# A change to a kernel

A Trainium2 kernel in raw Bass for eight cores. Each change is traced through the code before it is run; then its result is given, and at the end why.

## The reference

~~~python
import numpy as np
import jax
import jax.numpy as jnp
def _softmax(x, axis=-1):
    return jax.nn.softmax(x, axis=axis)
def _gelu(x):
    return jax.nn.gelu(x, approximate=True)
def _silu(x):
    return jax.nn.silu(x)
def _sigmoid(x):
    return jax.nn.sigmoid(x)
def _layernorm(x, axis=-1, eps=1e-05):
    m = jnp.mean(x, axis=axis, keepdims=True)
    v = jnp.var(x, axis=axis, keepdims=True)
    return (x - m) / jnp.sqrt(v + eps)
def _scatter_add(tgt, idx, src, axis=0):
    return tgt.at[idx].add(src)
def _segment_sum(src, seg, n):
    return jax.ops.segment_sum(src, seg, n)
kernel_name = 'mk_adj_resnorm_d1_adj_r2_dd10dc'
def setup_inputs(seed: int=0):
    np.random.seed(seed)
    _w = jnp.asarray
    def _rec_inputs():
        import jax
        import jax.numpy as jnp
        _gk = jax.random.key(seed)
        x = -0.0005207 + 1.001 * jax.random.normal(jax.random.fold_in(_gk, 1), (8192, 128), jnp.float32)
        _w = (1.0 + jnp.arange(8192, dtype=jnp.float32)) ** (-0.5)
        _w = _w / _w.mean()
        _pij = jnp.clip(0.00195312 * _w[:, None] * _w[None, :], 0.0, 1.0)
        _a = jax.random.uniform(jax.random.fold_in(_gk, 2), (8192, 8192)) < _pij
        _a = jnp.logical_or(_a, jnp.eye(8192, dtype=bool))
        _af = _a.astype(jnp.float32)
        _af = _af * jax.random.uniform(jax.random.fold_in(_gk, 3), (8192, 8192), jnp.float32, 0.05, 1)
        adj = _af
        return (x, adj)
    x, adj = _rec_inputs()
    def _L0_gnn_setup():
        import jax, jax.numpy as jnp
        import numpy as np
        ALPHA = 0.1
        N, F = (8192, 128)
        key = jax.random.key(seed)
        k1, k2, k3 = jax.random.split(key, 3)
        x = jax.random.normal(k1, (N, F), dtype=jnp.float32)
        adj = jax.random.uniform(k2, (N, N), dtype=jnp.float32)
        h = jax.random.normal(k3, (N, F), dtype=jnp.float32)
        return {'x': x, 'adj': adj, 'h': h}
    _L0_gnn_all = _L0_gnn_setup()
    _L0_gnn_in = {k: v for k, v in _L0_gnn_all.items() if k in ('h',)}
    del _L0_gnn_all
    return {'x': x, 'adj': adj, 'L0_gnn_h': _L0_gnn_in['h']}
def reference(x, adj, L0_gnn_h):
    import jax
    import jax.numpy as jnp
    def _L0_gnn_ref(x, adj, h):
        import jax, jax.numpy as jnp
        import numpy as np
        ALPHA = 0.1
        N, F = (8192, 128)
        return (1.0 - ALPHA) * (adj @ x) + ALPHA * h
    x = _layernorm(x + _L0_gnn_ref(x, adj, L0_gnn_h), axis=-1)
    return x
_drawn_inputs = setup_inputs
def setup_inputs(seed=0):
    import zlib
    import numpy as np
    out = dict(_drawn_inputs(seed))
    spreads = {}
    factors = {}
    for name, (base, spread) in spreads.items():
        noise = np.random.default_rng([zlib.crc32(name.encode()), seed]).standard_normal(out[name].shape)
        drawn = base * np.exp(spread * noise) if base else spread * noise
        out[name] = jnp.asarray(drawn.astype(out[name].dtype))
    for name, factor in factors.items():
        out[name] = (out[name] * factor).astype(out[name].dtype)
    return out
~~~

## The kernel

This version passes the check below.

~~~python
from contextlib import ExitStack
import numpy as np
import concourse.bass as bass
from concourse import mybir
from concourse.alu_op_type import AluOpType as ALU
CORES = 8
P = 128
N = 8192
F = 128
C = 4
W = C * P
G = N // W // CORES
T = N // W
KS = N // P
HALVES = 2
PART = C // HALVES
HALF = PART * P
ALPHA = 0.1
KEEP = 1.0 - ALPHA
EPS = 1e-5
RAW_COLUMNS, HEAD_COLUMNS, REST_COLUMNS = 16384, 6144, 6144
PAIRED = [1] * 3 + [2] * 14 + [1] * 14
FIRST = [2] * 5 + [1] * 8
SECOND = [1] * 12
TAIL = [1] * 4
LAST_BLOCKS = 2
ALL_ROWS = (0, C)
def pieces_of(groups):
    pieces, next_k = [], [0] * G
    for gs, sizes, rows in groups:
        for size in sizes:
            pieces.append((gs, next_k[gs[0]], size, rows))
            for g in gs:
                next_k[g] += size
    return pieces, next_k
PIECES, REACHED = pieces_of([((0,), [1], ALL_ROWS), ((1,), [1], ALL_ROWS), ((0, 1), PAIRED, ALL_ROWS), ((0,), FIRST, ALL_ROWS),
                             ((1,), SECOND + TAIL, ALL_ROWS)])
assert REACHED == [KS, KS - LAST_BLOCKS]
BULK = len(PIECES) - len(TAIL)
PIECES += [((1,), KS - LAST_BLOCKS, LAST_BLOCKS, (0, PART))]
PIECES += [((1,), k, 1, (PART, C)) for k in range(KS - LAST_BLOCKS, KS)]
END_OF_HALF = [len(PIECES) - LAST_BLOCKS - 1, len(PIECES) - 1]
LAST_OF = [max(n for n in range(BULK) if g in PIECES[n][0]) for g in range(G)]
def columns(piece):
    gs, _, blocks, (row, row_end) = piece
    return blocks * len(gs) * (row_end - row) * P
ENDS = np.cumsum([columns(piece) for piece in PIECES]).tolist()
LOADS = []
for n, (gs, k, _, _) in enumerate(PIECES):
    if 0 in gs and k % C == 0:
        LOADS.append(("x", k // C))
    LOADS.append(("adj", n))
AT = {load: i for i, load in enumerate(LOADS)}
def around(sizes, ring_columns):
    places, over, at = [], [], 0
    for size in sizes:
        if at + size > ring_columns:
            at = 0
        meets = [n for n, place in enumerate(places) if place.start < at + size and at < place.stop]
        over.append(max(meets, default=-1) + 1)
        places.append(slice(at, at + size))
        at += size
    return places, over
LOAD_SIZES = [C * F if what == "x" else columns(PIECES[i]) for what, i in LOADS]
PIECE_SIZES = [columns(piece) for piece in PIECES]
RAW_PLACE, RAW_NEEDS = around(LOAD_SIZES, RAW_COLUMNS)
HEAD_PLACE, HEAD_NEEDS = around(PIECE_SIZES, HEAD_COLUMNS)
REST_PLACE, REST_NEEDS = around(PIECE_SIZES, REST_COLUMNS)
assert max(HEAD_NEEDS + REST_NEEDS) <= END_OF_HALF[0]
COPY_AFTER, TURN_AFTER, VAR_AFTER, HALF_STD_AFTER, NEWTON_AFTER, NEWTON_STEPS = 4, 5, 7, 10, 10, 4
LOW_PARTS = [0, PART]
RESIDUAL_AT = [5 + 3 * g for g in range(G)]
SPLIT_AT = [at + 2 for at in RESIDUAL_AT]
LAY_AT = [at + 3 for at in SPLIT_AT]
def build(nc, x, adj, h, out):
    fp32, fp32r = mybir.dt.float32, mybir.dt.float32r
    ACT = mybir.ActivationFunctionType
    with ExitStack() as ctx:
        def sbuf(name, shape, dtype=fp32):
            return ctx.enter_context(nc.sbuf_tensor(name, shape, dtype))
        def psum(name):
            return ctx.enter_context(nc.psum_tensor(name, [P, W], fp32))
        def sem(name):
            return ctx.enter_context(nc.semaphore(name))
        raw = sbuf("raw", [P, RAW_COLUMNS])
        head = sbuf("head", [P, HEAD_COLUMNS], fp32r)
        rest = sbuf("rest", [P, REST_COLUMNS], fp32r)
        x_head = sbuf("x_head", [P, KS * F], fp32r)
        x_rest = sbuf("x_rest", [P, KS * F], fp32r)
        identity = sbuf("identity", [P, P])
        identity_r = sbuf("identity_r", [P, P], fp32r)
        residual = sbuf("residual", [P, G, C * F])
        residual_head = sbuf("residual_head", [P, G, C * F], fp32r)
        residual_rest = sbuf("residual_rest", [P, G, C * F], fp32r)
        y_t = sbuf("y_t", [P, W])
        last_t = sbuf("last_t", [P, W])
        centered = sbuf("centered", [P, C * F])
        normed = sbuf("normed", [P, G, C * F])
        stats = sbuf("stats", [P, G, C, 6])
        mean_var = sbuf("mean_var", [P, G, C, 2])
        minus_mean = sbuf("minus_mean", [P, G, C])
        eps_quarter = sbuf("eps_quarter", [P, 1])
        unused_root = sbuf("unused_root", [P, 1])
        half_std = sbuf("half_std", [P, G, C])
        inverse = sbuf("inverse", [P, G, C])
        ratio = sbuf("ratio", [P, G, C])
        std = sbuf("std", [P, G, C])
        rstd = sbuf("rstd", [P, G, C])
        acc = [psum(f"acc_{g}") for g in range(G)]
        tail = [psum(f"tail_{part}") for part in range(HALVES)]
        rows = [[psum(f"rows_{g}_{part}") for part in range(HALVES)] for g in range(G)]
        landed = {load: sem(f"{load[0]}_landed_{load[1]}") for load in LOADS}
        h_landed = sem("h_landed")
        head_ready = sem("head_ready")
        rest_ready = sem("rest_ready")
        piece_used = sem("piece_used")
        residual_steps = sem("residual_steps")
        residual_head_ready = sem("residual_head_ready")
        residual_rest_ready = sem("residual_rest_ready")
        y_t_ready = sem("y_t_ready")
        tail_ready = sem("tail_ready")
        last_t_ready = sem("last_t_ready")
        rows_ready = sem("rows_ready")
        stats_ready = sem("stats_ready")
        var_ready = sem("var_ready")
        minus_mean_ready = sem("minus_mean_ready")
        half_std_ready = sem("half_std_ready")
        centered_ready = sem("centered_ready")
        std_steps = sem("std_steps")
        rstd_ready = sem("rstd_ready")
        low_normed = [sem(f"low_normed_{g}") for g in range(G)]
        high_normed = [sem(f"high_normed_{g}") for g in range(G)]
        stored = sem("stored")
        zeroed = sem("zeroed")
        identity_ready = sem("identity_ready")
        identity_r_ready = sem("identity_r_ready")
        eps_ready = sem("eps_ready")
        block = ctx.enter_context(nc.Block())
        def raw_of(load):
            return raw[:, RAW_PLACE[AT[load]]]
        def head_of(load):
            what, i = load
            return x_head[:, i * C * F:(i + 1) * C * F] if what == "x" else head[:, HEAD_PLACE[i]]
        def rest_of(load):
            what, i = load
            return x_rest[:, i * C * F:(i + 1) * C * F] if what == "x" else rest[:, REST_PLACE[i]]
        def rows_of(g, c):
            return rows[g][c // PART][:, c % PART * F:(c % PART + 1) * F]
        @block.sync
        def _(sp):
            for load in LOADS:
                what, i = load
                if RAW_NEEDS[AT[load]]:
                    sp.wait_ge(rest_ready, RAW_NEEDS[AT[load]])
                if what == "x":
                    source = x[i]
                else:
                    source = adj[P * (ENDS[i] - columns(PIECES[i])):P * ENDS[i]].rearrange("(p w) -> p w", p=P)
                sp.dma_start(raw_of(load), source).then_inc(landed[load], 16)
                if load == ("adj", 3):
                    sp.dma_start(residual[:, :, :], h).then_inc(h_landed, 16)
            for g in range(G):
                if LOW_PARTS[g]:
                    sp.wait_ge(low_normed[g], 1)
                sp.wait_ge(high_normed[g], 1)
                sp.dma_start(out[:, g, :], normed[:, g, :]).then_inc(stored, 16)
            sp.wait_ge(stored, 16 * G)
        @block.gpsimd
        def _(pool):
            nc.gpsimd.memset(eps_quarter[:, :], EPS / 4).then_inc(eps_ready, 1)
            nc.gpsimd.memset(identity[:, :], 0.0).then_inc(zeroed, 1)
            pool.wait_ge(zeroed, 1)
            nc.gpsimd.affine_select(out=identity[:, :], in_=identity[:, :], compare_op=ALU.not_equal,
                                    fill=1.0, base=0, pattern=[[-1, P]],
                                    channel_multiplier=1).then_inc(identity_ready, 1)
        @block.scalar
        def _(act):
            def copy_acc(g):
                act.wait_ge(piece_used, LAST_OF[g] + 1)
                if g > 0:
                    act.wait_ge(rows_ready, HALVES * g)
                nc.scalar.activation(y_t[:, :], acc[g][:, :], ACT.Copy, scale=KEEP).then_inc(y_t_ready, 1)
            def make_half_std(g):
                act.wait_ge(var_ready, g + 1)
                nc.scalar.activation(half_std[:, g, :], mean_var[:, g, :, 1], ACT.Sqrt, scale=0.25,
                                     bias=eps_quarter[:, :]).then_inc(half_std_ready, 1)
            def center(g):
                act.wait_ge(minus_mean_ready, g + 1)
                if g > 0:
                    act.wait_ge(high_normed[g - 1], 1)
                for c in range(LOW_PARTS[g], C):
                    last = nc.scalar.activation(centered[:, c * F:(c + 1) * F], rows_of(g, c),
                                                ACT.Identity, bias=minus_mean[:, g, c:c + 1])
                last.then_inc(centered_ready, 1)
            def scale(g):
                act.wait_ge(centered_ready, g + 1)
                act.wait_ge(rstd_ready, g + 1)
                for c in range(LOW_PARTS[g], C):
                    last = nc.scalar.activation(normed[:, g, c * F:(c + 1) * F], centered[:, c * F:(c + 1) * F],
                                                ACT.Copy, scale=rstd[:, g, c:c + 1])
                last.then_inc(high_normed[g], 1)
            def split_residual(g):
                act.wait_ge(residual_steps, 2 * (g + 1))
                nc.scalar.copy(residual_head[:, g, :], residual[:, g, :]).then_inc(residual_head_ready, 1)
            act.wait_ge(eps_ready, 1)
            nc.scalar.activation(unused_root[:, :], eps_quarter[:, :], ACT.Sqrt)
            act.wait_ge(identity_ready, 1)
            nc.scalar.copy(identity_r[:, :], identity[:, :]).then_inc(identity_r_ready, 1)
            for load in LOADS:
                what, i = load
                if what == "adj":
                    for g in range(G):
                        if i == SPLIT_AT[g]:
                            split_residual(g)
                        if g < G - 1 and i == LAST_OF[g] + COPY_AFTER:
                            copy_acc(g)
                        if g < G - 1 and i == LAST_OF[g] + HALF_STD_AFTER:
                            make_half_std(g)
                act.wait_ge(landed[load], 16)
                if what == "adj" and HEAD_NEEDS[i]:
                    act.wait_ge(piece_used, HEAD_NEEDS[i])
                nc.scalar.copy(head_of(load), raw_of(load)).then_inc(head_ready, 1)
            copy_acc(G - 1)
            for g in range(G - 1):
                center(g)
            for g in range(G - 1):
                scale(g)
            make_half_std(G - 1)
            center(G - 1)
            scale(G - 1)
        @block.vector
        def _(dve):
            def make_residual(g):
                own = slice(g * C * F, (g + 1) * C * F)
                dve.wait_ge(h_landed, 16)
                dve.wait_ge(rest_ready, AT["x", g] + 1)
                nc.vector.scalar_tensor_tensor(out=residual[:, g, :], in0=residual[:, g, :], scalar=ALPHA,
                                               in1=x_rest[:, own].bitcast(fp32), op0=ALU.mult,
                                               op1=ALU.add).then_inc(residual_steps, 1)
                dve.wait_ge(residual_steps, 2 * g + 1)
                nc.vector.tensor_tensor(residual[:, g, :], residual[:, g, :], x_head[:, own].bitcast(fp32),
                                        ALU.add).then_inc(residual_steps, 1)
            def split_residual(g):
                dve.wait_ge(residual_head_ready, g + 1)
                nc.vector.tensor_tensor(residual_rest[:, g, :], residual[:, g, :],
                                        residual_head[:, g, :].bitcast(fp32),
                                        ALU.subtract).then_inc(residual_rest_ready, 1)
            def make_var(g):
                for c in range(C):
                    if c % PART == 0:
                        dve.wait_ge(rows_ready, HALVES * g + c // PART + 1)
                    nc.vector.bn_stats(stats[:, g, c, :], rows_of(g, c)).then_inc(stats_ready, 1)
                for c in range(C):
                    dve.wait_ge(stats_ready, C * g + c + 1)
                    last = nc.vector.bn_aggr(mean_var[:, g, c, :], stats[:, g, c, :])
                last.then_inc(var_ready, 1)
                dve.wait_ge(var_ready, g + 1)
                nc.vector.tensor_scalar(minus_mean[:, g, :], mean_var[:, g, :, 0], -1.0, None,
                                        ALU.mult).then_inc(minus_mean_ready, 1)
            def newton(g, step):
                if step == 0:
                    dve.wait_ge(half_std_ready, g + 1)
                    nc.vector.reciprocal(inverse[:, g, :], half_std[:, g, :]).then_inc(std_steps, 1)
                if step == 1:
                    dve.wait_ge(std_steps, 3 * g + 1)
                    nc.vector.scalar_tensor_tensor(out=ratio[:, g, :], in0=mean_var[:, g, :, 1], scalar=EPS,
                                                   in1=inverse[:, g, :], op0=ALU.add,
                                                   op1=ALU.mult).then_inc(std_steps, 1)
                if step == 2:
                    dve.wait_ge(std_steps, 3 * g + 2)
                    nc.vector.scalar_tensor_tensor(out=std[:, g, :], in0=ratio[:, g, :], scalar=0.25,
                                                   in1=half_std[:, g, :], op0=ALU.mult,
                                                   op1=ALU.add).then_inc(std_steps, 1)
                if step == 3:
                    dve.wait_ge(std_steps, 3 * g + 3)
                    nc.vector.reciprocal(rstd[:, g, :], std[:, g, :]).then_inc(rstd_ready, 1)
            def make_normed(g):
                dve.wait_ge(rstd_ready, g + 1)
                for c in range(LOW_PARTS[g]):
                    last = nc.vector.tensor_scalar(normed[:, g, c * F:(c + 1) * F], rows_of(g, c),
                                                   mean_var[:, g, c, 0:1], rstd[:, g, c:c + 1],
                                                   ALU.subtract, ALU.mult)
                last.then_inc(low_normed[g], 1)
            for load in LOADS:
                what, i = load
                if what == "adj":
                    for g in range(G):
                        if i == RESIDUAL_AT[g]:
                            make_residual(g)
                        if i == SPLIT_AT[g] + 1:
                            split_residual(g)
                        if g < G - 1 and i == LAST_OF[g] + VAR_AFTER:
                            make_var(g)
                        if g < G - 1 and 0 <= i - LAST_OF[g] - NEWTON_AFTER < NEWTON_STEPS:
                            newton(g, i - LAST_OF[g] - NEWTON_AFTER)
                dve.wait_ge(landed[load], 16)
                dve.wait_ge(head_ready, AT[load] + 1)
                if what == "adj" and REST_NEEDS[i]:
                    dve.wait_ge(piece_used, REST_NEEDS[i])
                nc.vector.tensor_tensor(rest_of(load), raw_of(load), head_of(load).bitcast(fp32),
                                        ALU.subtract).then_inc(rest_ready, 1)
            dve.wait_ge(y_t_ready, G)
            for part in range(HALVES):
                half = slice(part * HALF, (part + 1) * HALF)
                dve.wait_ge(tail_ready, part + 1)
                nc.vector.scalar_tensor_tensor(out=last_t[:, half], in0=tail[part][:, 0:HALF], scalar=KEEP,
                                               in1=y_t[:, half], op0=ALU.mult, op1=ALU.add).then_inc(last_t_ready, 1)
            make_var(G - 1)
            for step in range(NEWTON_STEPS):
                newton(G - 1, step)
            for g in range(G):
                if LOW_PARTS[g]:
                    make_normed(g)
        @block.tensor
        def _(pe):
            def sums(i):
                gs, _, _, (row, row_end) = PIECES[i]
                if i < BULK:
                    return [(acc[g][:, :], slice(n * W, (n + 1) * W)) for n, g in enumerate(gs)]
                parts = range(row // PART, row_end // PART)
                return [(tail[part][:, 0:HALF], slice(n * HALF, (n + 1) * HALF)) for n, part in enumerate(parts)]
            def multiply(i, x_parts, moving):
                _, first, blocks, _ = PIECES[i]
                width = columns(PIECES[i]) // blocks
                opens = first == 0 or i == BULK
                closes = i in LAST_OF or i in END_OF_HALF
                for j in range(blocks):
                    for x_part in x_parts:
                        for bank, cols in sums(i):
                            last = nc.tensor.matmul(
                                bank, x_part[:, (first + j) * F:(first + j + 1) * F],
                                moving[:, j * width + cols.start:j * width + cols.stop],
                                start=(opens and j == 0 and len(x_parts) == 2 and x_part is x_head),
                                stop=(closes and j == blocks - 1 and len(x_parts) == 1))
                return last
            def multiply_heads(i):
                gs, first, _, _ = PIECES[i]
                pe.wait_ge(head_ready, AT["adj", i] + 1)
                if 0 in gs and first % C == 0:
                    pe.wait_ge(rest_ready, AT["x", first // C] + 1)
                multiply(i, (x_head, x_rest), head[:, HEAD_PLACE[i]])
            def multiply_rests(i):
                pe.wait_ge(rest_ready, AT["adj", i] + 1)
                last = multiply(i, (x_head,), rest[:, REST_PLACE[i]])
                last.then_inc(tail_ready if i in END_OF_HALF else piece_used, 1)
            def lay_residual(g):
                if g == 0:
                    pe.wait_ge(identity_r_ready, 1)
                pe.wait_ge(residual_head_ready, g + 1)
                pe.wait_ge(residual_rest_ready, g + 1)
                for part in range(HALVES):
                    half = slice(part * PART * F, (part + 1) * PART * F)
                    nc.tensor.matmul(rows[g][part][:, 0:PART * F], identity_r[:, :], residual_head[:, g, half],
                                     start=True, stop=False)
                    nc.tensor.matmul(rows[g][part][:, 0:PART * F], identity_r[:, :], residual_rest[:, g, half],
                                     start=False, stop=False)
            def turn(g, source):
                for c in range(C):
                    if g == G - 1 and c % PART == 0:
                        pe.wait_ge(last_t_ready, c // PART + 1)
                    last = nc.tensor.matmul(rows_of(g, c), source[:, c * P:(c + 1) * P], identity[:, :],
                                            start=False, stop=(c % PART == PART - 1))
                    if c % PART == PART - 1:
                        last.then_inc(rows_ready, 1)
            pe.wait_ge(identity_ready, 1)
            for i in range(len(PIECES)):
                for g in range(G - 1):
                    if i == LAST_OF[g] + TURN_AFTER:
                        pe.wait_ge(y_t_ready, g + 1)
                        turn(g, y_t)
                if i < len(PIECES) - 1:
                    multiply_heads(i)
                if i > 0:
                    multiply_rests(i - 1)
                if i in LAY_AT:
                    lay_residual(LAY_AT.index(i))
            multiply_heads(len(PIECES) - 1)
            multiply_rests(len(PIECES) - 1)
            turn(G - 1, last_t)
def kernel(x, adj, L0_gnn_h):
    import concourse.bacc as bacc
    from concourse.bass_utils import run_bass_kernel_spmd
    x, adj, h = (np.asarray(a) for a in (x, adj, L0_gnn_h))
    adj_blocks = adj.reshape(CORES, G, P, C, T, P, C)
    x_tiles = x.reshape(T, P, C * F)
    h_blocks = h.reshape(CORES, G, P, C * F)
    arrays = []
    for core in range(CORES):
        order = [(core * G + t) % T for t in range(T)]
        turned = adj_blocks[core][:, :, :, order].transpose(3, 5, 4, 0, 2, 1).reshape(KS, P, G, C, P)
        pieces = [turned[k:k + blocks, :, gs[0]:gs[-1] + 1, row:row_end].transpose(1, 0, 2, 3, 4).ravel()
                  for gs, k, blocks, (row, row_end) in PIECES]
        arrays.append({
            "x": np.ascontiguousarray(x_tiles[order]),
            "adj": np.concatenate(pieces),
            "h": np.ascontiguousarray(h_blocks[core].transpose(1, 0, 2)),
        })
    nc = bacc.Bacc("TRN2", target_bir_lowering=False, num_devices=1)
    fp32 = mybir.dt.float32
    args = [nc.dram_tensor(name, a.shape, fp32, kind="ExternalInput").ap() for name, a in arrays[0].items()]
    out = nc.dram_tensor("out", (P, G, C * F), fp32, kind="ExternalOutput").ap()
    build(nc, *args, out)
    results = run_bass_kernel_spmd(nc, arrays, core_ids=list(range(CORES))).results
    return np.concatenate([r["out"].transpose(1, 0, 2).reshape(G * W, F) for r in results])
~~~

## The check

Each version is built for the chip and then run in the instruction-level simulator with its race detector on. The run must end, and the outputs must be finite and agree with the reference within bounds. A version can fail by a data race, a semaphore race, a deadlock, NaN or inf, wrong values, a read of memory that it has not written, or a refusal by the build. The simulator fills memory that was never written with NaN and refuses most reads of bytes that still belong to an earlier tile. The race detector takes semaphore waits and drains, with what follows from them, as order. Queue order serves between TensorE's matmuls and transposes, except in the row-tile case below; on another engine it does not order a compute instruction's write after an earlier compute instruction's read, whatever the distance. It also counts as data races, when nothing orders them, two engines on one PSUM bank and 32-partition quadrant, reads included; two matmuls from different row tiles of one tiling mode into one bank and quadrant; and two Pool instructions in which different Q7 cores both read or both write the same 16 partitions, the cores being counted from each operand's start partition. A wait on an engine's compute instruction covers its earlier compute instructions. Most reads of SBUF or PSUM bytes last written under another tensor's name are refused, padding included.

## Change 1, to the kernel above

~~~diff
--- before.py
+++ after.py
@@ -21,26 +21,26 @@
 RAW_COLUMNS, HEAD_COLUMNS, REST_COLUMNS = 16384, 6144, 6144
 PAIRED = [1] * 3 + [2] * 14 + [1] * 14
 FIRST = [2] * 5 + [1] * 8
-SECOND = [1] * 12
-TAIL = [1] * 4
-LAST_BLOCKS = 2
+HALF_FROM = 1 + sum(PAIRED)
+DIRECT = [KS - 2, KS - 1]
+HALF_SIZES = [[2] * 9, [2] * 7 + [1] * 2]
 ALL_ROWS = (0, C)
+ROWS_OF_HALF = [(0, PART), (PART, C)]
 def pieces_of(groups):
-    pieces, next_k = [], [0] * G
-    for gs, sizes, rows in groups:
+    pieces = []
+    for gs, k, sizes, rows in groups:
         for size in sizes:
-            pieces.append((gs, next_k[gs[0]], size, rows))
-            for g in gs:
-                next_k[g] += size
-    return pieces, next_k
-PIECES, REACHED = pieces_of([((0,), [1], ALL_ROWS), ((1,), [1], ALL_ROWS), ((0, 1), PAIRED, ALL_ROWS), ((0,), FIRST, ALL_ROWS),
-                             ((1,), SECOND + TAIL, ALL_ROWS)])
-assert REACHED == [KS, KS - LAST_BLOCKS]
-BULK = len(PIECES) - len(TAIL)
-PIECES += [((1,), KS - LAST_BLOCKS, LAST_BLOCKS, (0, PART))]
-PIECES += [((1,), k, 1, (PART, C)) for k in range(KS - LAST_BLOCKS, KS)]
-END_OF_HALF = [len(PIECES) - LAST_BLOCKS - 1, len(PIECES) - 1]
+            pieces.append((gs, k, size, rows))
+            k += size
+    return pieces
+PIECES = pieces_of([((0,), 0, [1], ALL_ROWS), ((1,), 0, [1], ALL_ROWS), ((0, 1), 1, PAIRED, ALL_ROWS),
+                    ((0,), HALF_FROM, FIRST, ALL_ROWS)])
+BULK = len(PIECES)
+PIECES += pieces_of([((1,), HALF_FROM, sizes, rows) for sizes, rows in zip(HALF_SIZES, ROWS_OF_HALF)])
+OPENS_HALF = [BULK, BULK + len(HALF_SIZES[0])]
+END_OF_HALF = [BULK + len(HALF_SIZES[0]) - 1, len(PIECES) - 1]
 LAST_OF = [max(n for n in range(BULK) if g in PIECES[n][0]) for g in range(G)]
+assert HALF_FROM + sum(FIRST) == HALF_FROM + sum(HALF_SIZES[0]) == HALF_FROM + sum(HALF_SIZES[1]) + len(DIRECT) == KS
 def columns(piece):
     gs, _, blocks, (row, row_end) = piece
     return blocks * len(gs) * (row_end - row) * P
@@ -50,6 +50,8 @@
     if 0 in gs and k % C == 0:
         LOADS.append(("x", k // C))
     LOADS.append(("adj", n))
+RINGED = len(LOADS)
+LOADS += [("direct", n) for n in range(len(DIRECT))]
 AT = {load: i for i, load in enumerate(LOADS)}
 def around(sizes, ring_columns):
     places, over, at = [], [], 0
@@ -61,17 +63,19 @@
         places.append(slice(at, at + size))
         at += size
     return places, over
-LOAD_SIZES = [C * F if what == "x" else columns(PIECES[i]) for what, i in LOADS]
+LOAD_SIZES = [C * F if what == "x" else columns(PIECES[i]) for what, i in LOADS[:RINGED]]
 PIECE_SIZES = [columns(piece) for piece in PIECES]
 RAW_PLACE, RAW_NEEDS = around(LOAD_SIZES, RAW_COLUMNS)
 HEAD_PLACE, HEAD_NEEDS = around(PIECE_SIZES, HEAD_COLUMNS)
 REST_PLACE, REST_NEEDS = around(PIECE_SIZES, REST_COLUMNS)
-assert max(HEAD_NEEDS + REST_NEEDS) <= END_OF_HALF[0]
 COPY_AFTER, TURN_AFTER, VAR_AFTER, HALF_STD_AFTER, NEWTON_AFTER, NEWTON_STEPS = 4, 5, 7, 10, 10, 4
-LOW_PARTS = [0, PART]
+ROWS_T_AFTER, HALF_TURN_AFTER, HALF_VAR_AFTER, HALF_HALF_STD_AFTER, HALF_NEWTON_AFTER, CENTER_AFTER = 3, 4, 6, 8, 8, 6
+UNITS = [(0, 0, C), (1, 0, PART), (1, PART, C)]
+BY_ACT = [C, 0, 1]
 RESIDUAL_AT = [5 + 3 * g for g in range(G)]
 SPLIT_AT = [at + 2 for at in RESIDUAL_AT]
 LAY_AT = [at + 3 for at in SPLIT_AT]
+DIRECT_COLUMNS = PART * P
 def build(nc, x, adj, h, out):
     fp32, fp32r = mybir.dt.float32, mybir.dt.float32r
     ACT = mybir.ActivationFunctionType
@@ -92,9 +96,11 @@
         residual = sbuf("residual", [P, G, C * F])
         residual_head = sbuf("residual_head", [P, G, C * F], fp32r)
         residual_rest = sbuf("residual_rest", [P, G, C * F], fp32r)
-        y_t = sbuf("y_t", [P, W])
+        y_t = sbuf("y_t", [P, G, W])
         last_t = sbuf("last_t", [P, W])
-        centered = sbuf("centered", [P, C * F])
+        direct = sbuf("direct", [P, len(DIRECT), DIRECT_COLUMNS])
+        x_direct = sbuf("x_direct", [P, len(DIRECT) * F])
+        centered = sbuf("centered", [P, G, C * F])
         normed = sbuf("normed", [P, G, C * F])
         stats = sbuf("stats", [P, G, C, 6])
         mean_var = sbuf("mean_var", [P, G, C, 2])
@@ -117,19 +123,19 @@
         residual_steps = sem("residual_steps")
         residual_head_ready = sem("residual_head_ready")
         residual_rest_ready = sem("residual_rest_ready")
-        y_t_ready = sem("y_t_ready")
-        tail_ready = sem("tail_ready")
+        y_t_ready = [sem(f"y_t_ready_{g}") for g in range(G)]
+        x_direct_ready = sem("x_direct_ready")
         last_t_ready = sem("last_t_ready")
-        rows_ready = sem("rows_ready")
+        rows_ready = [sem(f"rows_ready_{u}") for u in range(len(UNITS))]
         stats_ready = sem("stats_ready")
         var_ready = sem("var_ready")
         minus_mean_ready = sem("minus_mean_ready")
         half_std_ready = sem("half_std_ready")
-        centered_ready = sem("centered_ready")
+        centered_ready = [sem(f"centered_ready_{u}") for u in range(len(UNITS))]
         std_steps = sem("std_steps")
         rstd_ready = sem("rstd_ready")
-        low_normed = [sem(f"low_normed_{g}") for g in range(G)]
-        high_normed = [sem(f"high_normed_{g}") for g in range(G)]
+        normed_by_dve = [sem(f"normed_by_dve_{u}") for u in range(len(UNITS))]
+        normed_by_act = [sem(f"normed_by_act_{u}") for u in range(len(UNITS))]
         stored = sem("stored")
         zeroed = sem("zeroed")
         identity_ready = sem("identity_ready")
@@ -146,9 +152,18 @@
             return x_rest[:, i * C * F:(i + 1) * C * F] if what == "x" else rest[:, REST_PLACE[i]]
         def rows_of(g, c):
             return rows[g][c // PART][:, c % PART * F:(c % PART + 1) * F]
+        def chunks_of(u):
+            g, low, high = UNITS[u]
+            return slice(low, high)
+        def by_dve(u):
+            g, low, high = UNITS[u]
+            return range(low, high - BY_ACT[u])
+        def by_act(u):
+            g, low, high = UNITS[u]
+            return range(high - BY_ACT[u], high)
         @block.sync
         def _(sp):
-            for load in LOADS:
+            for load in LOADS[:RINGED]:
                 what, i = load
                 if RAW_NEEDS[AT[load]]:
                     sp.wait_ge(rest_ready, RAW_NEEDS[AT[load]])
@@ -159,12 +174,17 @@
                 sp.dma_start(raw_of(load), source).then_inc(landed[load], 16)
                 if load == ("adj", 3):
                     sp.dma_start(residual[:, :, :], h).then_inc(h_landed, 16)
-            for g in range(G):
-                if LOW_PARTS[g]:
-                    sp.wait_ge(low_normed[g], 1)
-                sp.wait_ge(high_normed[g], 1)
-                sp.dma_start(out[:, g, :], normed[:, g, :]).then_inc(stored, 16)
-            sp.wait_ge(stored, 16 * G)
+            for n in range(len(DIRECT)):
+                start = P * (ENDS[-1] + n * DIRECT_COLUMNS)
+                source = adj[start:start + P * DIRECT_COLUMNS].rearrange("(p w) -> p w", p=P)
+                sp.dma_start(direct[:, n, :], source).then_inc(landed["direct", n], 16)
+            for u, (g, low, high) in enumerate(UNITS):
+                if len(by_dve(u)):
+                    sp.wait_ge(normed_by_dve[u], 1)
+                if len(by_act(u)):
+                    sp.wait_ge(normed_by_act[u], 1)
+                sp.dma_start(out[:, g, low * F:high * F], normed[:, g, low * F:high * F]).then_inc(stored, 16)
+            sp.wait_ge(stored, 16 * len(UNITS))
         @block.gpsimd
         def _(pool):
             nc.gpsimd.memset(eps_quarter[:, :], EPS / 4).then_inc(eps_ready, 1)
@@ -177,28 +197,25 @@
         def _(act):
             def copy_acc(g):
                 act.wait_ge(piece_used, LAST_OF[g] + 1)
-                if g > 0:
-                    act.wait_ge(rows_ready, HALVES * g)
-                nc.scalar.activation(y_t[:, :], acc[g][:, :], ACT.Copy, scale=KEEP).then_inc(y_t_ready, 1)
-            def make_half_std(g):
-                act.wait_ge(var_ready, g + 1)
-                nc.scalar.activation(half_std[:, g, :], mean_var[:, g, :, 1], ACT.Sqrt, scale=0.25,
-                                     bias=eps_quarter[:, :]).then_inc(half_std_ready, 1)
-            def center(g):
-                act.wait_ge(minus_mean_ready, g + 1)
-                if g > 0:
-                    act.wait_ge(high_normed[g - 1], 1)
-                for c in range(LOW_PARTS[g], C):
-                    last = nc.scalar.activation(centered[:, c * F:(c + 1) * F], rows_of(g, c),
-                                                ACT.Identity, bias=minus_mean[:, g, c:c + 1])
-                last.then_inc(centered_ready, 1)
-            def scale(g):
-                act.wait_ge(centered_ready, g + 1)
-                act.wait_ge(rstd_ready, g + 1)
-                for c in range(LOW_PARTS[g], C):
-                    last = nc.scalar.activation(normed[:, g, c * F:(c + 1) * F], centered[:, c * F:(c + 1) * F],
+                nc.scalar.activation(y_t[:, g, :], acc[g][:, :], ACT.Copy, scale=KEEP).then_inc(y_t_ready[g], 1)
+            def make_half_std(u):
+                g = UNITS[u][0]
+                act.wait_ge(var_ready, u + 1)
+                nc.scalar.activation(half_std[:, g, chunks_of(u)], mean_var[:, g, chunks_of(u), 1], ACT.Sqrt,
+                                     scale=0.25, bias=eps_quarter[:, :]).then_inc(half_std_ready, 1)
+            def center(u, c):
+                g = UNITS[u][0]
+                act.wait_ge(minus_mean_ready, u + 1)
+                nc.scalar.activation(centered[:, g, c * F:(c + 1) * F], rows_of(g, c), ACT.Identity,
+                                     bias=minus_mean[:, g, c:c + 1]).then_inc(centered_ready[u], 1)
+            def scale(u):
+                g = UNITS[u][0]
+                act.wait_ge(centered_ready[u], len(by_act(u)))
+                act.wait_ge(rstd_ready, u + 1)
+                for c in by_act(u):
+                    last = nc.scalar.activation(normed[:, g, c * F:(c + 1) * F], centered[:, g, c * F:(c + 1) * F],
                                                 ACT.Copy, scale=rstd[:, g, c:c + 1])
-                last.then_inc(high_normed[g], 1)
+                last.then_inc(normed_by_act[u], 1)
             def split_residual(g):
                 act.wait_ge(residual_steps, 2 * (g + 1))
                 nc.scalar.copy(residual_head[:, g, :], residual[:, g, :]).then_inc(residual_head_ready, 1)
@@ -206,28 +223,29 @@
             nc.scalar.activation(unused_root[:, :], eps_quarter[:, :], ACT.Sqrt)
             act.wait_ge(identity_ready, 1)
             nc.scalar.copy(identity_r[:, :], identity[:, :]).then_inc(identity_r_ready, 1)
-            for load in LOADS:
+            for load in LOADS[:RINGED]:
                 what, i = load
                 if what == "adj":
                     for g in range(G):
                         if i == SPLIT_AT[g]:
                             split_residual(g)
-                        if g < G - 1 and i == LAST_OF[g] + COPY_AFTER:
+                        if i == LAST_OF[g] + COPY_AFTER:
                             copy_acc(g)
-                        if g < G - 1 and i == LAST_OF[g] + HALF_STD_AFTER:
-                            make_half_std(g)
+                    if i == LAST_OF[0] + HALF_STD_AFTER:
+                        make_half_std(0)
+                    if i == END_OF_HALF[0] + HALF_HALF_STD_AFTER:
+                        make_half_std(1)
+                    if i >= END_OF_HALF[0] + CENTER_AFTER:
+                        center(0, i - END_OF_HALF[0] - CENTER_AFTER)
                 act.wait_ge(landed[load], 16)
                 if what == "adj" and HEAD_NEEDS[i]:
                     act.wait_ge(piece_used, HEAD_NEEDS[i])
                 nc.scalar.copy(head_of(load), raw_of(load)).then_inc(head_ready, 1)
-            copy_acc(G - 1)
-            for g in range(G - 1):
-                center(g)
-            for g in range(G - 1):
-                scale(g)
-            make_half_std(G - 1)
-            center(G - 1)
-            scale(G - 1)
+            scale(0)
+            make_half_std(2)
+            for c in by_act(2):
+                center(2, c)
+            scale(2)
         @block.vector
         def _(dve):
             def make_residual(g):
@@ -245,43 +263,51 @@
                 nc.vector.tensor_tensor(residual_rest[:, g, :], residual[:, g, :],
                                         residual_head[:, g, :].bitcast(fp32),
                                         ALU.subtract).then_inc(residual_rest_ready, 1)
-            def make_var(g):
-                for c in range(C):
-                    if c % PART == 0:
-                        dve.wait_ge(rows_ready, HALVES * g + c // PART + 1)
+            def make_rows_t(part):
+                half = slice(part * HALF, (part + 1) * HALF)
+                dve.wait_ge(y_t_ready[1], 1)
+                dve.wait_ge(piece_used, END_OF_HALF[part] + 1)
+                nc.vector.scalar_tensor_tensor(out=last_t[:, half], in0=tail[part][:, 0:HALF], scalar=KEEP,
+                                               in1=y_t[:, 1, half], op0=ALU.mult, op1=ALU.add).then_inc(last_t_ready, 1)
+            def make_var(u):
+                g, low, high = UNITS[u]
+                dve.wait_ge(rows_ready[u], (high - low) // PART)
+                for c in range(low, high):
                     nc.vector.bn_stats(stats[:, g, c, :], rows_of(g, c)).then_inc(stats_ready, 1)
-                for c in range(C):
+                for c in range(low, high):
                     dve.wait_ge(stats_ready, C * g + c + 1)
                     last = nc.vector.bn_aggr(mean_var[:, g, c, :], stats[:, g, c, :])
                 last.then_inc(var_ready, 1)
-                dve.wait_ge(var_ready, g + 1)
-                nc.vector.tensor_scalar(minus_mean[:, g, :], mean_var[:, g, :, 0], -1.0, None,
+                dve.wait_ge(var_ready, u + 1)
+                nc.vector.tensor_scalar(minus_mean[:, g, chunks_of(u)], mean_var[:, g, chunks_of(u), 0], -1.0, None,
                                         ALU.mult).then_inc(minus_mean_ready, 1)
-            def newton(g, step):
+            def newton(u, step):
+                g, own = UNITS[u][0], chunks_of(u)
                 if step == 0:
-                    dve.wait_ge(half_std_ready, g + 1)
-                    nc.vector.reciprocal(inverse[:, g, :], half_std[:, g, :]).then_inc(std_steps, 1)
+                    dve.wait_ge(half_std_ready, u + 1)
+                    nc.vector.reciprocal(inverse[:, g, own], half_std[:, g, own]).then_inc(std_steps, 1)
                 if step == 1:
-                    dve.wait_ge(std_steps, 3 * g + 1)
-                    nc.vector.scalar_tensor_tensor(out=ratio[:, g, :], in0=mean_var[:, g, :, 1], scalar=EPS,
-                                                   in1=inverse[:, g, :], op0=ALU.add,
+                    dve.wait_ge(std_steps, 3 * u + 1)
+                    nc.vector.scalar_tensor_tensor(out=ratio[:, g, own], in0=mean_var[:, g, own, 1], scalar=EPS,
+                                                   in1=inverse[:, g, own], op0=ALU.add,
                                                    op1=ALU.mult).then_inc(std_steps, 1)
                 if step == 2:
-                    dve.wait_ge(std_steps, 3 * g + 2)
-                    nc.vector.scalar_tensor_tensor(out=std[:, g, :], in0=ratio[:, g, :], scalar=0.25,
-                                                   in1=half_std[:, g, :], op0=ALU.mult,
+                    dve.wait_ge(std_steps, 3 * u + 2)
+                    nc.vector.scalar_tensor_tensor(out=std[:, g, own], in0=ratio[:, g, own], scalar=0.25,
+                                                   in1=half_std[:, g, own], op0=ALU.mult,
                                                    op1=ALU.add).then_inc(std_steps, 1)
                 if step == 3:
-                    dve.wait_ge(std_steps, 3 * g + 3)
-                    nc.vector.reciprocal(rstd[:, g, :], std[:, g, :]).then_inc(rstd_ready, 1)
-            def make_normed(g):
-                dve.wait_ge(rstd_ready, g + 1)
-                for c in range(LOW_PARTS[g]):
+                    dve.wait_ge(std_steps, 3 * u + 3)
+                    nc.vector.reciprocal(rstd[:, g, own], std[:, g, own]).then_inc(rstd_ready, 1)
+            def make_normed(u):
+                g = UNITS[u][0]
+                dve.wait_ge(rstd_ready, u + 1)
+                for c in by_dve(u):
                     last = nc.vector.tensor_scalar(normed[:, g, c * F:(c + 1) * F], rows_of(g, c),
                                                    mean_var[:, g, c, 0:1], rstd[:, g, c:c + 1],
                                                    ALU.subtract, ALU.mult)
-                last.then_inc(low_normed[g], 1)
-            for load in LOADS:
+                last.then_inc(normed_by_dve[u], 1)
+            for load in LOADS[:RINGED]:
                 what, i = load
                 if what == "adj":
                     for g in range(G):
@@ -289,44 +315,47 @@
                             make_residual(g)
                         if i == SPLIT_AT[g] + 1:
                             split_residual(g)
-                        if g < G - 1 and i == LAST_OF[g] + VAR_AFTER:
-                            make_var(g)
-                        if g < G - 1 and 0 <= i - LAST_OF[g] - NEWTON_AFTER < NEWTON_STEPS:
-                            newton(g, i - LAST_OF[g] - NEWTON_AFTER)
+                    if i == LAST_OF[0] + VAR_AFTER:
+                        make_var(0)
+                    if 0 <= i - LAST_OF[0] - NEWTON_AFTER < NEWTON_STEPS:
+                        newton(0, i - LAST_OF[0] - NEWTON_AFTER)
+                    if i == END_OF_HALF[0] + ROWS_T_AFTER:
+                        make_rows_t(0)
+                    if i == END_OF_HALF[0] + HALF_VAR_AFTER:
+                        make_var(1)
+                    if i >= END_OF_HALF[0] + HALF_NEWTON_AFTER:
+                        newton(1, i - END_OF_HALF[0] - HALF_NEWTON_AFTER)
                 dve.wait_ge(landed[load], 16)
+                if load == ("x", DIRECT[0] // C):
+                    nc.vector.tensor_scalar(x_direct[:, :], raw_of(load)[:, DIRECT[0] % C * F:], KEEP, None,
+                                            ALU.mult).then_inc(x_direct_ready, 1)
                 dve.wait_ge(head_ready, AT[load] + 1)
                 if what == "adj" and REST_NEEDS[i]:
                     dve.wait_ge(piece_used, REST_NEEDS[i])
                 nc.vector.tensor_tensor(rest_of(load), raw_of(load), head_of(load).bitcast(fp32),
                                         ALU.subtract).then_inc(rest_ready, 1)
-            dve.wait_ge(y_t_ready, G)
-            for part in range(HALVES):
-                half = slice(part * HALF, (part + 1) * HALF)
-                dve.wait_ge(tail_ready, part + 1)
-                nc.vector.scalar_tensor_tensor(out=last_t[:, half], in0=tail[part][:, 0:HALF], scalar=KEEP,
-                                               in1=y_t[:, half], op0=ALU.mult, op1=ALU.add).then_inc(last_t_ready, 1)
-            make_var(G - 1)
+            make_rows_t(1)
+            for step in range(END_OF_HALF[1] + 1 - END_OF_HALF[0] - HALF_NEWTON_AFTER, NEWTON_STEPS):
+                newton(1, step)
+            make_normed(1)
+            make_var(2)
             for step in range(NEWTON_STEPS):
-                newton(G - 1, step)
-            for g in range(G):
-                if LOW_PARTS[g]:
-                    make_normed(g)
+                newton(2, step)
+            make_normed(2)
         @block.tensor
         def _(pe):
             def sums(i):
                 gs, _, _, (row, row_end) = PIECES[i]
                 if i < BULK:
-                    return [(acc[g][:, :], slice(n * W, (n + 1) * W)) for n, g in enumerate(gs)]
-                parts = range(row // PART, row_end // PART)
-                return [(tail[part][:, 0:HALF], slice(n * HALF, (n + 1) * HALF)) for n, part in enumerate(parts)]
+                    return [(acc[g][:, :], slice(n * W, (n + 1) * W), i == LAST_OF[g]) for n, g in enumerate(gs)]
+                return [(tail[row // PART][:, 0:HALF], slice(0, HALF), i in END_OF_HALF)]
             def multiply(i, x_parts, moving):
                 _, first, blocks, _ = PIECES[i]
                 width = columns(PIECES[i]) // blocks
-                opens = first == 0 or i == BULK
-                closes = i in LAST_OF or i in END_OF_HALF
+                opens = first == 0 or i in OPENS_HALF
                 for j in range(blocks):
                     for x_part in x_parts:
-                        for bank, cols in sums(i):
+                        for bank, cols, closes in sums(i):
                             last = nc.tensor.matmul(
                                 bank, x_part[:, (first + j) * F:(first + j + 1) * F],
                                 moving[:, j * width + cols.start:j * width + cols.stop],
@@ -342,7 +371,7 @@
             def multiply_rests(i):
                 pe.wait_ge(rest_ready, AT["adj", i] + 1)
                 last = multiply(i, (x_head,), rest[:, REST_PLACE[i]])
-                last.then_inc(tail_ready if i in END_OF_HALF else piece_used, 1)
+                last.then_inc(piece_used, 1)
             def lay_residual(g):
                 if g == 0:
                     pe.wait_ge(identity_r_ready, 1)
@@ -354,29 +383,37 @@
                                      start=True, stop=False)
                     nc.tensor.matmul(rows[g][part][:, 0:PART * F], identity_r[:, :], residual_rest[:, g, half],
                                      start=False, stop=False)
-            def turn(g, source):
-                for c in range(C):
-                    if g == G - 1 and c % PART == 0:
-                        pe.wait_ge(last_t_ready, c // PART + 1)
+            def turn(u, source):
+                g, low, high = UNITS[u]
+                for c in range(low, high):
                     last = nc.tensor.matmul(rows_of(g, c), source[:, c * P:(c + 1) * P], identity[:, :],
-                                            start=False, stop=(c % PART == PART - 1))
+                                            start=False, stop=(c % PART == PART - 1), is_transpose=True)
                     if c % PART == PART - 1:
-                        last.then_inc(rows_ready, 1)
+                        last.then_inc(rows_ready[u], 1)
+            def multiply_direct(n):
+                pe.wait_ge(landed["direct", n], 16)
+                for c in range(PART, C):
+                    nc.tensor.matmul(rows_of(1, c), direct[:, n, (c - PART) * P:(c - PART + 1) * P],
+                                     x_direct[:, n * F:(n + 1) * F], start=False, stop=False)
             pe.wait_ge(identity_ready, 1)
             for i in range(len(PIECES)):
-                for g in range(G - 1):
-                    if i == LAST_OF[g] + TURN_AFTER:
-                        pe.wait_ge(y_t_ready, g + 1)
-                        turn(g, y_t)
-                if i < len(PIECES) - 1:
-                    multiply_heads(i)
+                if i == LAST_OF[0] + TURN_AFTER:
+                    pe.wait_ge(y_t_ready[0], 1)
+                    turn(0, y_t[:, 0, :])
+                if i == END_OF_HALF[0] + HALF_TURN_AFTER:
+                    pe.wait_ge(last_t_ready, 1)
+                    turn(1, last_t)
+                multiply_heads(i)
                 if i > 0:
                     multiply_rests(i - 1)
                 if i in LAY_AT:
                     lay_residual(LAY_AT.index(i))
-            multiply_heads(len(PIECES) - 1)
+            pe.wait_ge(x_direct_ready, 1)
+            multiply_direct(0)
             multiply_rests(len(PIECES) - 1)
-            turn(G - 1, last_t)
+            multiply_direct(1)
+            pe.wait_ge(last_t_ready, HALVES)
+            turn(2, last_t)
 def kernel(x, adj, L0_gnn_h):
     import concourse.bacc as bacc
     from concourse.bass_utils import run_bass_kernel_spmd
@@ -390,6 +427,7 @@
         turned = adj_blocks[core][:, :, :, order].transpose(3, 5, 4, 0, 2, 1).reshape(KS, P, G, C, P)
         pieces = [turned[k:k + blocks, :, gs[0]:gs[-1] + 1, row:row_end].transpose(1, 0, 2, 3, 4).ravel()
                   for gs, k, blocks, (row, row_end) in PIECES]
+        pieces += [turned[k, :, 1, PART:C].ravel() for k in DIRECT]
         arrays.append({
             "x": np.ascontiguousarray(x_tiles[order]),
             "adj": np.concatenate(pieces),
~~~

### Trace

1. The hunks, in order.
   - Constants: group 1's last k-blocks split into two half-row runs, with `DIRECT = [62, 63]` kept out of the rings.
   - `LOADS` gains two "direct" entries behind `RINGED`; an assert goes; `UNITS` and `BY_ACT = [C, 0, 1]` appear.
   - SBUF: `y_t` and `centered` gain G; `direct` and `x_direct` are new.
   - Semaphores: `tail_ready` goes; per-unit and per-group lists arrive.
   - SP: direct loads and three stores.
   - ACT: `copy_acc`, `center`, `scale` re-placed.
   - DVE: `make_rows_t`, per-unit variance and Newton, `x_direct`.
   - PE: `closes` per bank, every piece increments `piece_used`, `turn` uses `is_transpose=True`, `multiply_direct` added.
   - Host: direct blocks appended to `adj`.

2. Piece counts. `HALF_FROM` = 1+3+28+14 = 46. `BULK` = 2+31+13 = 46. Half 0 is pieces 46..54, half 1 is 55..63, so `OPENS_HALF` = [46, 55], `END_OF_HALF` = [54, 63], `LAST_OF` = [45, 32]. Group 0 reaches 46+18 = 64; half 0 reaches 64; half 1 reaches 62 and the direct blocks add 62 and 63. Every product is counted once.

3. Direct data. The host ravels `turned[k, :, 1, PART:C]`, which is 128 rows of 256; SP reads 128·256 elements from `P * (ENDS[-1] + n * 256)`. These agree. `x_direct` takes columns 256.. of x tile 15, which are blocks 62 and 63, times `KEEP`. `lhsT` [k, row] and `rhs` [k, F] give rows by F, the layout of `rows_of`. Values agree.

4. SBUF in bytes per partition: raw 65536, head and rest 49152, x_head and x_rest 65536, identities 1024, residuals 12288, y_t 4096, last_t 2048, direct 2048, x_direct 1024, centered 4096, normed 4096, small tensors 456. The total is 211400. The Trainium skill gives about 208 KiB usable. It fits by about 1,400 bytes, barring allocations the code does not show. PSUM is 2+2+4 = 8 banks. Semaphores number about 117.

5. Does the read of raw for `x_direct` race with raw reuse? The read precedes the subtraction that increments `rest_ready` on DVE, and SP waits on `rest_ready` before overwriting. A wait on a compute instruction covers its engine's earlier compute instructions, so this closes. PE waits `x_direct_ready` and `landed["direct", n]`.

6. Could the inserted waits deadlock?
   - ACT i=36: `copy_acc(1)` needs `piece_used` 33, which needs heads 33 and rests 32, both earlier on ACT and DVE.
   - ACT i=49: `copy_acc(0)` needs 46, available after heads 46.
   - PE i=50: turn(0). DVE i=52: make_var(0). ACT i=55: half std. DVE i=55..58: Newton.
   - DVE i=57: make_rows_t(0) needs `piece_used` 55, available after heads 55. PE i=58: turn(1). DVE i=60: make_var(1). ACT i=62: half std. DVE i=62, 63: steps 0 and 1; the loop afterwards is range(2, 4).
   - ACT i=60..63: `center(0, 0..3)`.
   - The end: `make_rows_t(1)` needs `piece_used` 64, which PE reaches in `multiply_rests(63)` before it waits `last_t_ready` 2.
   
   No cycle. The dropped assert guarded the old diversion to `tail_ready`; now every piece increments `piece_used`, so ring waits count correctly.

7. Counters. `stats_ready` reaches 4, 6, 8, matching `C * g + c + 1` for units 0, 1, 2. `rows_ready` receives 2, 1, 1, matching `(high - low) // PART`. `std_steps` advances three per unit. `centered_ready` receives 4 for unit 0 and 1 for unit 2. Each has one incrementing engine.

8. Does `is_transpose=True` with `start=False` still add to the residual? The no-add rule in the Trainium skill is for 1- and 2-byte transposes; it says an fp32 transpose sets the bits, which implies the ordinary route but does not state accumulation outright. Source, identity and output are fp32. This remains a modest uncertainty.

9. Removed waits on `y_t`: the old `rows_ready` wait protected a shared buffer; each g now has its own slice. `centered` likewise lost its `high_normed` wait and gained a slice. Both close by the new G dimension.

10. PSUM banks, unit by unit.
    - Unit 0: ACT's `center` waits `minus_mean_ready` 1, after DVE's `bn_stats`; DVE does not read rows[0] again because `by_dve(0)` is empty.
    - Unit 1: only DVE reads rows[1][0], while PE writes rows[1][1], another bank.
    - Unit 2: `by_dve(2)` is range(2, 3) and `by_act(2)` is range(3, 4). `rows_of(1, 2)` and `rows_of(1, 3)` are both in `rows[1][1]`, columns 0..127 and 128..255 of one bank, all four quadrants.

11. Are those two reads ordered? ACT runs `make_half_std(2)`, then `center(2, 3)`, which waits `minus_mean_ready` 3, then `scale(2)`. DVE runs make_var(2), Newton, then `make_normed(2)`, whose only wait is `rstd_ready` 3, a DVE increment. DVE's link to ACT is `half_std_ready` 3, attached to the activation before `center`, so it does not cover `center`. DVE never waits `centered_ready[2]`. In the other direction, `center` waits only `minus_mean_ready`, which precedes `make_normed`; `rstd_ready` is waited in `scale`, after `center` in ACT's program. Nothing orders the pair.

12. What did the earlier code do? `LOW_PARTS = [0, PART]` gave DVE chunks 0 and 1 in rows[1][0] and ACT chunks 2 and 3 in rows[1][1], so banks differed. The new split falls inside a bank. The Trainium skill says that ScalarE reading with VectorE reading one bank and quadrant collides, disjoint columns included.

13. Weighing: the arithmetic, counters and space hold on the printed lines. The fp32 transpose is a small doubt. The unordered reads of `rows[1][1]` by `center(2, 3)` and `make_normed(2)` lack an order on every schedule, and the detector counts reads. The forecast is a data race on that PSUM bank.

Verdict before the run: it fails with a data race (chance of passing: 7 in 100).

### Result

The version failed with a data race.

~~~text
PsumBankConflict: PSUM bank conflict (core 0): DVE READ(rows_1_1) and the earlier Activation READ(rows_1_1) both use PSUM bank 7, partitions 0-31, and nothing orders them: the earlier instruction is Activation instruction #98 and engine DVE is only synchronized with Activation instructions through #97.
Prior Instruction I-470 : ACT Activation wait:S[minus_mean_ready]>=3 out=[dt.float32@centered_set+896:[[1024, 128], [1, 128]]] in=[dt.float32@rows_1_1_set+128:[[512, 128], [1, 128]], dt.float32@minus_mean_set+7:[[8, 128], [1, 1]], 1, 0] func=ActivationFunctionType.Identity  update:S[centered_ready_2]++1
Current Instruction I-856 : DVE TensorScalarPtr wait:S[rstd_ready]>=3 out=[dt.float32@normed_set+768:[[1024, 128], [1, 128]]] in=[dt.float32@rows_1_1_set:[[512, 128], [1, 128]], dt.float32@mean_var_set+12:[[16, 128], [1, 1]], dt.float32@rstd_set+6:[[8, 128], [1, 1]]] op0=AluOpType.subtract reverse0=False op1=AluOpType.mult reverse1=False apply_transpose=False is_tensor_scalar_addr=False is_scalar_tensor_tensor=False is_tensor_tensor_scan=False negate_second_output=False  update:S[normed_by_dve_2]++1
~~~

## Trying a fix

Step 11 found this fault: I-470 is `center(2, 3)`, I-856 the read in `make_normed(2)`, both in `rows_1_1`, bank 7. DVE must wait for `centered_ready[2]`, which I-470 already increments; the guard leaves unit 1, without ACT chunks, unchanged, and the split stays.

~~~diff
--- before.py
+++ after.py
@@ -302,4 +302,6 @@
             def make_normed(u):
                 g = UNITS[u][0]
+                if len(by_act(u)):
+                    dve.wait_ge(centered_ready[u], len(by_act(u)))
                 dve.wait_ge(rstd_ready, u + 1)
                 for c in by_dve(u):
~~~

The new wait puts the DVE read of bank 7 after ACT's only read of it outside DVE's own chain. No cycle arises: `center(2, 3)` needs `minus_mean_ready` 3, given before Newton. The count is 1 from one engine, and no buffer is added. What the race may have hidden is a wrong value: whether the fp32 `is_transpose=True` matmuls with `start=False` add to the laid residual is still untested. That is the main remaining doubt. Chance of passing: 86 in 100.

The patched version passed the check.

The run confirms the wait: the check ends with no race and values within bounds, so the forecast's doubt about the residual is settled in the simulator; the patched version was not run on a chip. It cures the fault. It gives up the freedom of the DVE read of chunk 2 to overlap ACT's centering of chunk 3, while the split `BY_ACT = [C, 0, 1]` stays. The printed code shows no second place to mend.

## Why change 1 failed

The deciding rule is the check's: two engines may not use one PSUM bank and quadrant unordered, reads included.

In the kernel before the change, `LOW_PARTS = [0, PART]` kept the two engines' normalising reads in different banks.

On a chip the hazard is real: overlapping ScalarE and VectorE reads of one bank and quadrant raise `PSUM_COLLISION` and mostly return wrong data, disjoint columns included. Whether these two overlap in time is not run.

The trace in hindsight. The cause named is the real one. Steps 10 and 11 decided it, and both hold. The semaphores that step 4 puts at about 117 are exactly 116, namely 64 adj, 16 x, 2 direct and 34 others. The SBUF total of 211400 bytes, the piece counts and the counter values recount correctly. The patched version settles, in the simulator, step 8's doubt about `is_transpose=True` adding to the residual, and the space and deadlock questions. No step rested on left-out lines.

To carry over. When a change moves the split of work between ScalarE and VectorE, check whether the new boundary falls inside one PSUM bank, with both engines on a common 32-partition quadrant. If so, find a wait, on either engine, that covers the other engine's access itself and not only an instruction issued before it.
